# A change to a kernel

A Trainium2 kernel in raw Bass. Each change is traced through the code before it is run; then its result is given, and at the end why.

## The inputs

The reference program's inputs, by name, type and shape:

~~~text
x: float32 [64, 64, 256]
ctx_2048: float32 [64, 64, 256]
mask_BxS2_ff1: float32 [64, 64]
g_xattn: float32 [2]
g_ffn: float32 [2]
L0_xattn_Wq: float32 [64, 64]
L0_xattn_bq: float32 [64]
L0_xattn_Wk: float32 [64, 64]
L0_xattn_bk: float32 [64]
L0_xattn_Wv: float32 [64, 64]
L0_xattn_bv: float32 [64]
L0_xattn_Wo: float32 [64, 64]
L0_xattn_bo: float32 [64]
L0_ffn_router_w: float32 [256, 8]
L0_ffn_gate_proj: float32 [8, 256, 128]
L0_ffn_up_proj: float32 [8, 256, 128]
L0_ffn_down_proj: float32 [8, 128, 256]
L1_xattn_Wq: float32 [256, 256]
L1_xattn_bq: float32 [256]
L1_xattn_Wk: float32 [256, 256]
L1_xattn_bk: float32 [256]
L1_xattn_Wv: float32 [256, 256]
L1_xattn_bv: float32 [256]
L1_xattn_Wqf: float32 [64, 16]
L1_xattn_Wkf: float32 [64, 16]
L1_xattn_Wo: float32 [256, 256]
L1_xattn_bo: float32 [256]
L1_ffn_ln_w: float32 [256]
L1_ffn_ff_ln_w: float32 [256]
L1_ffn_wq: float32 [256, 2048]
L1_ffn_wk: float32 [256, 512]
L1_ffn_wv: float32 [256, 512]
L1_ffn_wo: float32 [2048, 256]
L1_ffn_wg: float32 [256, 16]
L1_ffn_w1: float32 [16, 256, 256]
L1_ffn_w3: float32 [16, 256, 256]
L1_ffn_w2: float32 [16, 256, 256]
~~~

## The kernel

This version passes the check below. Parts that the changes do not touch are left out, as marked.

~~~python
from contextlib import ExitStack
import numpy as np
import concourse.bass as bass
from concourse import mybir
fp32 = mybir.dt.float32
fp32r = mybir.dt.float32r
ALU = mybir.AluOpType
ACT = mybir.ActivationFunctionType
AX = mybir.AxisListType.X
BATCH, SEQ, DIM = 64, 64, 256
ROWS = BATCH * SEQ
PART = 128
TILES = ROWS // PART
EPS = 1e-5
class Tile:
    def __init__(self, k, c):
        self.k, self.c = k, c
        self.n = 2 * k + c
        self.slot = c % 2
        self.turn = k + c // 2
        self.live = not isinstance(k, int) or 0 <= self.n < TILES
    def plus(self, d):
        return Tile(self.k, self.c + d)
def past(eng, sem, count):
    if not (isinstance(count, int) and count <= 0):
        eng.wait_ge(sem, count)
# ... lines 27 to 42 left out
class Router:
    def __init__(self, nc, st, name, stage, h, c, EXPERTS, TOP, norm, GRP, slot=None, wk=None, expert=None, rows=None):
        sb = lambda n, s, d=fp32: st.enter_context(nc.sbuf_tensor(f"{name}_r_{n}", s, d))
# ... lines 46 to 67 left out
        self.slot = sb("slot", [PART, n, TOP], U32)[:] if slot is None else slot
# ... lines 69 to 71 left out
        self.const_in, self.zeroed, self.router_ready = sem("const_in"), sem("zeroed"), sem("router_ready")
# ... lines 73 to 81 left out
        for dst, src in ((self.router, c[self.stage + "_router"]), (self.tri, c["moe_tri"]), (self.ones, c["moe_ones"]),
                         (self.thr, c["moe_thr"]), (self.order, c["moe_order"])):
# ... lines 84 to 155 left out
    def choose(self, dve, first, tiles, graded):
        s = slice(first, first + tiles)
        E, route, ticks, top8, TOP = self.EXPERTS, self.route, self.ticks, self.top8, self.TOP
# ... lines 159 to 174 left out
    def rank(self, pe, out):
        E, n = self.EXPERTS, self.n
# ... lines 177 to 179 left out
        mm = pe.matmul(ranks, self.tri[:], self.picked[:], start=True, stop=False)
# ... lines 181 to 187 left out
    def place(self, dve):
        E, n, route, ticks, run, pad = self.EXPERTS, self.n, self.route, self.ticks, self.run, self.pad
# ... lines 190 to 197 left out
        now, d = 0, 1
        while d < E:
# ... lines 200 to 202 left out
            now, d = 1 - now, 2 * d
# ... lines 204 to 228 left out
    def weigh(self, dve):
        E, n, route, ticks, weight, wsum = self.EXPERTS, self.n, self.route, self.ticks, self.weight, self.wsum
# ... lines 231 to 278 left out
def stage_softmax_attention(nc, x_in, x_out, ctx, c):
    HEADS, GROUPS, KC, T, HALF, PAIRS = 16, 4, 8, 256, 2, 8
# ... lines 281 to 284 left out
    sb = lambda n, s, d=fp32: st.enter_context(nc.sbuf_tensor("soft_" + n, s, d))
    sem = lambda n: nc.alloc_semaphore("soft_" + n)
    with st:
# ... lines 288 to 308 left out
        packed, sums = sb("packed", [PART, 2, T]), sb("sums", [PART, 2, T])
        rsum, on = sb("rsum", [PART, T]), sb("on", [PART, 2, T])
# ... lines 311 to 313 left out
        ps = lambda n, w: st.enter_context(nc.psum_tensor("soft_" + n, [PART, w], fp32))
        p_a, p_b = ps("pa", 4 * T), ps("pb", 4 * T)
# ... lines 316 to 319 left out
        const_in, zeroed, gate_ready, shift_ready = sem("const_in"), sem("zeroed"), sem("gate"), sem("shift")
# ... lines 321 to 323 left out
        qk_ready, qkrot_ready, v_ready = sem("qk"), sem("qkrot"), sem("v")
# ... lines 325 to 330 left out
        rsum_ready, on_ready, wo_ready = sem("rsum"), sem("on"), sem("wo")
# ... lines 332 to 341 left out
        def pair(k):
            return k // 2, (2 * (k % 2), 2 * (k % 2) + 1)
        with nc.Block() as block:
# ... lines 345 to 393 left out
            def _(pool):
# ... lines 395 to 397 left out
                pool.memset(top[:].bitcast(fp32), 0.0).then_inc(zeroed, 1)
                pool.memset(vaug[:], 0.0).then_inc(zeroed, 1)
                pool.wait_ge(zeroed, 5)
                pool.memset(vaug[:, :, :, :, KC:2 * KC], 1.0).then_inc(zeroed, 1)
                pool.wait_ge(zeroed, 6)
                route.clear(pool)
                pool.wait_ge(rep_init, 1)
                for i in every:
# ... lines 406 to 428 left out
                    if live(n):
# ... lines 430 to 433 left out
                        pool.tensor_tensor(roped[:], by_cos[:], by_sin[:], ALU.add).then_inc(roped_ready, 1)
# ... lines 435 to 437 left out
                    if live(t):
                        pool.wait_ge(rsum_ready, t + 1)
                        past(pool, wo_ready, t - 1)
                        pool.tensor_tensor(on[:, t % 2, :], packed[:, t % 2, :], rsum[:], ALU.mult).then_inc(on_ready, 1)
# ... lines 442 to 447 left out
            def _(act):
                act.wait_ge(const_in, 16 * NCONST)
                act.wait_ge(zeroed, 6)
# ... lines 451 to 454 left out
                def exp(i, k):
                    if live(i):
                        act.wait_ge(b_ready, PAIRS * i + k + 1)
# ... lines 458 to 466 left out
                for i in every:
# ... lines 468 to 479 left out
                    if live(n) or live(i + 3):
                        act.wait_ge(v_ready, i + 4)
# ... lines 482 to 514 left out
            def _(dve):
                dve.wait_ge(const_in, 16 * NCONST)
                dve.wait_ge(zeroed, 6)
# ... lines 518 to 523 left out
                def rope(n, rotated):
# ... lines 525 to 529 left out
                    for s in range(2):
                        b = 2 * s + int(rotated)
                        dve.scalar_tensor_tensor(out=out[:, s * T:(s + 1) * T], in0=p_x[1][:, s * T:(s + 1) * T],
                                                 scalar=cols[:, b:b + 1], in1=table[:, s * T:(s + 1) * T],
                                                 op0=ALU.add, op1=ALU.mult).then_inc(done, 1)
                def maxima(i, at):
# ... lines 536 to 539 left out
                    dve.wait_ge(a_ready, PAIRS * n + k + 1)
# ... lines 541 to 546 left out
                for i in every:
# ... lines 548 to 566 left out
                    if live(new):
                        dve.wait_ge(rstd_ready, new + 1)
                        past(dve, qkrot_ready, new - 1)
                        dve.tensor_scalar(xn[:, new % 2, :], xt[:, new % RING, :], mv[:, 0:1], rstd[:],
                                          ALU.subtract, ALU.mult).then_inc(xn_ready, 1)
# ... lines 572 to 585 left out
                    if live(t):
                        dve.wait_ge(pack_in[t % 2], PACK * (t // 2 + 1))
                        past(dve, on_ready, t)
                        dve.reciprocal(rsum[:], sums[:, t % 2, :]).then_inc(rsum_ready, 1)
            @block.tensor
            def _(pe):
# ... lines 592 to 624 left out
                def values(i, g):
                    if not live(i):
                        return
                    pe.wait_ge(prob_ready, PAIRS * i + 2 * g + 2)
# ... lines 629 to 650 left out
                for i in every:
# ... lines 652 to 677 left out
                    if live(n):
                        pe.wait_ge(a_done, PAIRS * (n + 1))
# ... lines 680 to 686 left out
                    if mm is not None:
                        mm.then_inc(v_ready, 1)
# ... lines 689 to 694 left out
                    if live(t):
                        pe.wait_ge(on_ready, t + 1)
                        past(pe, sin_done, 2 * min(i + 5, TILES))
                        past(pe, y_ready, t)
                        pe.matmul(p_x[1][:, 0:T], w_out[:], on[:, t % 2, :], start=True, stop=True).then_inc(wo_ready, 1)
# ... lines 700 to 724 left out
def _layout_softmax_attention(a):
# ... lines 726 to 735 left out
    for r, at in enumerate(rows):
        w_out[r, 64 * (at // 64):64 * (at // 64) + 64] = Wo[:, at % 64]
    cols = np.zeros((128, 8), f)
    bq, bk, bo, bv = (np.asarray(a[f"L0_xattn_b{n}"]) for n in ("q", "k", "o", "v"))
# ... lines 740 to 746 left out
CHUNK = 512
CHUNKS = ROWS // CHUNK
def stage_experts(nc, name, x_in, x_out, w_gate, w_up, w_down, c, EXPERTS, HIDDEN, TOP, norm, skip=None):
    KC = DIM // PART
# ... lines 751 to 760 left out
    GROUPS = NEW // GRP
# ... lines 762 to 772 left out
    with st:
        def sb(n, s, d=fp32, of=st):
            return of.enter_context(nc.sbuf_tensor(f"{name}_{n}", s, d))
# ... lines 776 to 783 left out
        at = sb("at", [PART, 2, MC, PART])
# ... lines 785 to 797 left out
        bank = lambda n: st.enter_context(nc.psum_tensor(f"{name}_{n}", [PART, CHUNK], fp32))
        p_t, p_gu, p_at, p_y = ([bank(f"{n}{i}") for i in range(2)] for n in ("pt", "pgu", "pat", "py"))
# ... lines 800 to 815 left out
        with nc.Block() as block:
            @block.sync
            def _(sp):
# ... lines 819 to 832 left out
                for dst, src in zip((slot_id[:, 0:COUNT[0], :], wk[:, 0:COUNT[0], :], expert_of[:, 0:BLOCKS[0]]), c[name + "_tables"]):
                    sp.dma_start(dst, src).then_inc(table_in, 16)
# ... lines 835 to 952 left out
            def _(dve):
                sums = Ticks()
# ... lines 955 to 980 left out
                if norm == "layer":
# ... lines 982 to 984 left out
                    dve.tensor_scalar(wk[:], wk[:], gate[:], None, ALU.mult).then_inc(gated, 1)
                    dve.wait_ge(gated, 1)
                def combine(t):
# ... lines 988 to 990 left out
                    for k in range(TOP):
                        past(dve, added, sums.n if k else 0)
                        op = dve.scalar_tensor_tensor(out=row, in0=yg[:, t % 2, k, :], scalar=wk[:, t, k:k + 1], in1=row,
                                                      op0=ALU.mult, op1=ALU.add)
                        if norm == "layer" and k == TOP - 1:
                            op.then_inc(final, 1)
                        else:
                            op.then_inc(added, sums.one())
                    if norm == "rms":
                        dve.wait_ge(added, sums.n)
                        dve.scalar_tensor_tensor(out=row, in0=row, scalar=gate[:], in1=sk[:, t % SUMS, :],
                                                 op0=ALU.mult, op1=ALU.add).then_inc(final, 1)
                dve.wait_ge(table_in, 48)
                dve.wait_ge(gate_ready, 1)
                for b in range(-2, ALL + 1):
                    if b + 2 < ALL:
                        dve.wait_ge(xhi_ready, b + 3)
                        past(dve, gu_mm, b + 1)
                        dve.tensor_tensor(xt_lo[:, b % 2, :, :], p_t[b % 2][:, 0:DIM].rearrange("p (k t) -> p k t", k=KC),
                                          xt_hi[:, b % 2, :, :].bitcast(fp32), ALU.subtract).then_inc(xlo_ready, 1)
                    if 0 <= b + 1 < ALL:
                        dve.wait_ge(silu_ready, b + 2)
                        past(dve, at_mm, b)
                        dve.tensor_tensor(act_f[:, (b + 1) % 2, :], silu[:, (b + 1) % 2, :],
                                          p_gu[(b + 1) % 2][:, HIDDEN:W2], ALU.mult).then_inc(act_ready, 1)
                    if b >= 1:
# ... lines 1017 to 1019 left out
                        dve.tensor_copy(ys[:, n % 3, :], p_y[n % 2][:, 0:DIM]).then_inc(y_ready, 1)
# ... lines 1021 to 1026 left out
            def _(pe):
                pe.wait_ge(const_in, 32)
                for g in range(GROUPS):
                    for i in range(2):
                        past(pe, route.ht_ready, 2 * (g - 1) + i + 1)
                        route.turn(pe, GRP * g + 2 * i, 2, p_t[i], ident[:])
                    past(pe, route.score_out, g - 1)
                    route.grade(pe, g, GRP, p_y[g % 2], ht)
# ... lines 1035 to 1040 left out
                def turn_rows(b):
                    pe.wait_ge(xs_in[b % 3], 16 * (b // 3 + 1))
                    past(pe, xlo_ready, b - 1)
                    for k in range(KC):
                        mm = pe.transpose(p_t[b % 2][:, k * PART:(k + 1) * PART], xs[:, b % 3, k * PART:(k + 1) * PART],
# ... lines 1046 to 1064 left out
                def down(b, e):
                    pe.wait_ge(at_ready, b + 1)
                    past(pe, y_ready, b - 1)
                    for m in range(MC):
                        mm = pe.matmul(p_y[b % 2][:, 0:DIM], at[:, b % 2, m, :],
# ... lines 1070 to 1096 left out
def stage_linear_attention(nc, x_in, x_out, ctx, c):
    KC, TPC, HEADS, HC, F = 2, CHUNK // PART, 16, 16, 64
    PAIRS, HALF = HEADS // 2, 4
    E = HC + 1
    WQ, WK, WV, WFQ, WFK, WEND = 0, 512, 1024, 1536, 2048, 2560
    st = ExitStack()
    sb = lambda n, s, d=fp32: st.enter_context(nc.sbuf_tensor(f"la_{n}", s, d))
    sem = lambda n: nc.alloc_semaphore(f"la_{n}")
    with st:
# ... lines 1106 to 1109 left out
        bv, bo = sb("bv", [PART, DIM]), sb("bo", [PART, DIM])
        gate, half_neg = sb("gate", [PART, 1]), sb("half_neg", [PART, TPC])
        rows = sb("rows", [PART, 2, 2, TPC, DIM])
        stats, mv = sb("stats", [PART, TPC, 6]), sb("mv", [PART, TPC, 2])
        var_eps, rstd = sb("var_eps", [PART, TPC]), sb("rstd", [PART, TPC])
        hn = sb("hn", [PART, TPC, DIM])
        t_hi, t_lo = (sb(n, [PART, 2, 2, KC, CHUNK], fp32r) for n in ("t_hi", "t_lo"))
        qk_hi, qk_lo = (sb(n, [PART, 2, 4, CHUNK], fp32r) for n in ("qk_hi", "qk_lo"))
        qf = sb("qf", [PART, 2, PAIRS, CHUNK])
        kf = sb("kf", [PART, 2, HEADS * F])
        vb = sb("vb", [PART, 2, PAIRS, 2, 2, E])
        kv = sb("kv", [PART, 2, PAIRS, 2, 2, E])
        den, rden = sb("den", [PART, HALF, 2]), sb("rden", [PART, HALF, 2])
        on, o_t = sb("on", [PART, 2, DIM]), sb("o_t", [PART, 2, DIM])
        xr, y, xo = sb("xr", [PART, 2, DIM]), sb("y", [PART, DIM]), sb("xo", [PART, 2, DIM])
        bank = lambda n: st.enter_context(nc.psum_tensor(f"la_{n}", [PART, CHUNK], fp32))
        p_t, p_k, p_v, p_kv, p_q, p_y = (bank(n) for n in ("ptt", "pk", "pv", "pkv", "pq", "py"))
        p_p = [bank(f"pp{i}") for i in range(2)]
        const_in, zeroed, gate_ready = sem("const_in"), sem("zeroed"), sem("gate")
        whi_ready, wlo_ready = sem("whi"), sem("wlo")
        in_s = [sem(f"in{i}") for i in range(2)]
        xr_s = [sem(f"xr{i}") for i in range(2)]
        stat, var_ready, rstd_ready, hn_ready = sem("stat"), sem("var"), sem("rstd"), sem("hn")
        t_ready, thi_ready, tlo_ready = sem("t"), sem("thi"), sem("tlo")
        qk_mm, qkhi_ready, qklo_ready, qf_mm, qf_ready = sem("qk_mm"), sem("qkhi"), sem("qklo"), sem("qf_mm"), sem("qf")
        kf_mm, kf_ready, v_mm, v_ready = sem("kf_mm"), sem("kf"), sem("v_mm"), sem("v")
        kv_mm, kv_low, kv_high = sem("kv_mm"), sem("kv_low"), sem("kv_high")
        q_mm, den_ready, on_ready = sem("q_mm"), sem("den"), sem("on")
        ot_mm, ot_ready, y_mm, y_ready, xo_ready = sem("ot_mm"), sem("ot"), sem("y_mm"), sem("y"), sem("xo")
        held = sem("held")
        stored = [sem(f"stored{i}") for i in range(2)]
# ... lines 1141 to 1152 stand in the diff
                self.ch, self.t = ch.plus(t // TPC), t % TPC
                self.live = live(self.ch)
                self.n = TPC * self.ch.n + self.t
                self.slot = self.t % 2
# ... lines 1157 to 1160 left out
        TRANSPOSE, QK, QF = (1, TPC, 1), (5, 4, 2), (0, PAIRS, 2)
        with nc.Block() as block:
            @block.sync
            def _(sp):
                for dst, name in ((raw, "la_w"), (w_out, "la_w_out"), (ident, "ident"), (cols, "la_cols"),
                                  (mask, "la_mask"), (bv, "la_bv"), (bo, "la_bo")):
                    sp.dma_start(dst[:], c[name]).then_inc(const_in, 16)
                def load(ch):
                    for k, src in enumerate((x_in, ctx)):
                        sp.dma_start(rows[:, ch.slot, k, :, :],
                                     src[bass.ds(ch.n * TPC, TPC)].rearrange("t p d -> p t d")).then_inc(in_s[ch.slot], 16)
                load(Tile(0, 0))
                load(Tile(0, 1))
                def chunk_step(ch):
                    after = ch.plus(2)
                    if live(after) and after.c >= 2:
                        hold(sp, t_ready, TPC * (ch.n + 1), held)
                        load(after)
                    for t in range(TPC):
                        r = Row(ch, t - 4)
                        if r.live:
                            sp.dma_start(xr[:, r.slot, :], x_in[r.n]).then_inc(xr_s[r.slot], 16)
                            hold(sp, xo_ready, r.n + 1, held)
                            sp.dma_start(x_out[r.n], xo[:, r.slot, :]).then_inc(stored[r.slot], 16)
                program(sp, chunk_step)
                for s in range(2):
                    sp.wait_ge(stored[s], 16 * TILES // 2)
            @block.gpsimd
            def _(pool):
                pool.memset(half_neg[:], -0.5).then_inc(zeroed, 1)
                pool.memset(vb[:], 0.0).then_inc(zeroed, 1)
# ... lines 1192 to 1198 stand in the diff
                        pool.wait_ge(var_ready, new.n + 1)
                        pool.tensor_tensor(rstd[:], var_eps[:], half_neg[:], ALU.pow).then_inc(rstd_ready, 1)
                program(pool, chunk_step)
            @block.scalar
            def _(act):
# ... lines 1204 to 1206 left out
                def chunk_step(ch):
                    new = ch.plus(1)
                    for t in range(TPC):
                        r = Row(ch, t - 1)
                        for half in range(2):
                            if r.live:
                                n = 2 * r.n + half
# ... lines 1214 to 1220 stand in the diff
                                act.activation(t_hi[:, new.slot, :, :, m * PART:(m + 1) * PART],
                                               p_t[:].rearrange("p (x k t) -> p x k t", x=2, k=KC), ACT.Copy
                                               ).then_inc(thi_ready, 1)
                            for m in due(t, half, *QK) if live(new) else ():
                                act.wait_ge(qk_mm, 4 * new.n + m + 1)
                                act.activation(qk_hi[:, new.slot, m, :], p_p[m % 2][:], ACT.Identity,
                                               bias=cols[:, m:m + 1]).then_inc(qkhi_ready, 1)
                            for m in due(t, half, *QF) if live(ch) else ():
                                act.wait_ge(qf_mm, PAIRS * ch.n + m + 1)
                                act.activation(qf[:, ch.slot, m, :], p_p[m % 2][:], ACT.Relu).then_inc(qf_ready, 1)
                        r = Row(ch, t - 3)
                        if r.live:
                            act.wait_ge(ot_mm, r.n + 1)
                            past(act, y_mm, r.n - 1)
                            act.activation(o_t[:, r.slot, :], p_y[:, 0:DIM], ACT.Copy).then_inc(ot_ready, 1)
                program(act, chunk_step)
            @block.vector
            def _(dve):
                dve.wait_ge(const_in, 16 * 7)
                dve.wait_ge(whi_ready, 1)
                dve.tensor_tensor(w_lo[:], raw[:], w_hi[:].bitcast(fp32), ALU.subtract).then_inc(wlo_ready, 1)
                dve.wait_ge(gate_ready, 1)
                dve.wait_ge(zeroed, 5)
                def statistics(ch):
                    dve.wait_ge(in_s[ch.slot], 32 * (ch.turn + 1))
                    for t in range(TPC):
                        dve.bn_stats(stats[:, t, :], rows[:, ch.slot, 0, t, :]).then_inc(stat, 1)
                    hold(dve, stat, 2 * TPC * ch.n + TPC, held)
                    for t in range(TPC):
# ... lines 1250 to 1252 left out
                def normalise(ch):
                    dve.wait_ge(rstd_ready, ch.n + 1)
                    past(dve, t_ready, TPC * ch.n)
                    for t in range(TPC):
                        dve.tensor_scalar(hn[:, t, :], rows[:, ch.slot, 0, t, :], mv[:, t, 0:1], rstd[:, t:t + 1],
                                          ALU.subtract, ALU.mult).then_inc(hn_ready, 1)
                def chunk_step(ch):
                    new = ch.plus(1)
                    for t in range(TPC):
                        now, r1, r2, r4 = Row(ch, t), Row(ch, t - 1), Row(ch, t - 2), Row(ch, t - 4)
                        for half in range(2):
                            if now.live:
                                dve.wait_ge(kf_mm, 2 * now.n + half + 1)
                                past(dve, kv_mm, 2 * (now.n - 1))
                                dve.tensor_scalar(kf[:, now.slot, half * CHUNK:(half + 1) * CHUNK], p_k[:], 0.0,
                                                  mask[:, bass.ds(now.n, 1)], ALU.max, ALU.mult).then_inc(kf_ready, 1)
                            if r1.live:
                                n = 2 * r1.n + half
# ... lines 1271 to 1283 stand in the diff
                            if t == 0 and live(new):
                                (statistics, normalise)[half](new)
                            for m in due(t, half, *TRANSPOSE) if live(new) else ():
                                dve.wait_ge(thi_ready, TPC * new.n + m + 1)
                                at = slice(m * PART, (m + 1) * PART)
                                dve.tensor_tensor(t_lo[:, new.slot, :, :, at],
                                                  p_t[:].rearrange("p (x k t) -> p x k t", x=2, k=KC),
                                                  t_hi[:, new.slot, :, :, at].bitcast(fp32), ALU.subtract
                                                  ).then_inc(tlo_ready, 1)
                            for m in due(t, half, *QK) if live(new) else ():
                                dve.wait_ge(qkhi_ready, 4 * new.n + m + 1)
                                dve.scalar_tensor_tensor(out=qk_lo[:, new.slot, m, :], in0=p_p[m % 2][:],
                                                         scalar=cols[:, m:m + 1],
                                                         in1=qk_hi[:, new.slot, m, :].bitcast(fp32),
                                                         op0=ALU.add, op1=ALU.subtract).then_inc(qklo_ready, 1)
                            if r4.live and half == 1:
# ... lines 1300 to 1302 left out
                                dve.tensor_tensor(y[:], p_y[:, DIM:2 * DIM], bo[:], ALU.add).then_inc(y_ready, 1)
                                dve.wait_ge(y_ready, r4.n + 1)
                                dve.wait_ge(xr_s[r4.slot], 16 * (r4.turn + 1))
                                dve.scalar_tensor_tensor(out=xo[:, r4.slot, :], in0=y[:], scalar=gate[:],
                                                         in1=xr[:, r4.slot, :], op0=ALU.mult, op1=ALU.add).then_inc(xo_ready, 1)
                            if r2.live:
                                n = 2 * r2.n + half
# ... lines 1310 to 1327 stand in the diff
                pe.wait_ge(const_in, 16 * 7)
                pe.wait_ge(wlo_ready, 1)
                pe.wait_ge(zeroed, 5)
                def products(out, pairs):
                    todo = [xy for lh, ll, rh, rl in pairs for xy in ((lh, rh), (lh, rl), (ll, rh))]
                    for n, (x, y) in enumerate(todo):
                        mm = pe.matmul(out, x, y, start=(n == 0), stop=(n == len(todo) - 1))
                    return mm
                def output(r):
                    pe.wait_ge(ot_ready, r.n + 1)
                    past(pe, y_ready, r.n)
                    for k in range(KC):
                        mm = pe.matmul(p_y[:, DIM:2 * DIM], o_t[:, r.slot, k * PART:(k + 1) * PART],
                                       w_out[:, k, :], start=(k == 0), stop=(k == KC - 1))
                    mm.then_inc(y_mm, 1)
                def chunk_step(ch):
                    new = ch.plus(1)
                    for t in range(TPC):
                        now, r1, r2, r3, r4 = (Row(ch, t - d) for d in range(5))
                        for half in range(2):
                            if now.live:
                                past(pe, kf_ready, 2 * now.n + half)
                                if t == 0 and half == 0:
                                    pe.wait_ge(qklo_ready, 4 * (ch.n + 1))
                                tok = slice(t * PART, (t + 1) * PART)
                                products(p_k[:], [(qk_hi[:, ch.slot, 2 + half, tok], qk_lo[:, ch.slot, 2 + half, tok],
                                                   w_hi[:, WFK:WFK + CHUNK], w_lo[:, WFK:WFK + CHUNK])]
                                         ).then_inc(kf_mm, 1)
                            if r1.live:
                                if half == 0:
                                    pe.wait_ge(v_ready, 2 * (r1.n + 1))
                                pe.wait_ge(kf_ready, 2 * r1.n + half + 1)
                                past(pe, kv_low, 2 * r1.n + half)
# ... lines 1361 to 1370 stand in the diff
                                tok = slice(t * PART, (t + 1) * PART)
                                products(p_v[:, 0:DIM], [(t_hi[:, ch.slot, 1, k, tok], t_lo[:, ch.slot, 1, k, tok],
                                                          w_hi[:, WV + k * DIM:WV + (k + 1) * DIM],
                                                          w_lo[:, WV + k * DIM:WV + (k + 1) * DIM])
                                                         for k in range(KC)]).then_inc(v_mm, 1)
                            for m in due(t, half, *TRANSPOSE) if live(new) else ():
# ... lines 1377 to 1380 left out
                                for k in range(KC):
                                    at = slice(k * PART, (k + 1) * PART)
                                    pe.transpose(p_t[:, k * PART:(k + 1) * PART], hn[:, m, at], ident[:])
                                    mm = pe.transpose(p_t[:, DIM + k * PART:DIM + (k + 1) * PART],
                                                      rows[:, new.slot, 1, m, at], ident[:])
                                mm.then_inc(t_ready, 1)
                            for m in due(t, half, *QF) if live(ch) else ():
                                if m >= 2:
                                    pe.wait_ge(qf_ready, PAIRS * ch.n + m - 1)
                                at = WFQ + (m % HALF) * PART
                                products(p_p[m % 2][:], [(w_hi[:, at:at + PART], w_lo[:, at:at + PART],
                                                          qk_hi[:, ch.slot, m // HALF, :],
                                                          qk_lo[:, ch.slot, m // HALF, :])]).then_inc(qf_mm, 1)
                            for m in due(t, half, *QK) if live(new) else ():
                                if m == 0:
                                    pe.wait_ge(tlo_ready, TPC * (new.n + 1))
                                if m < 2:
                                    past(pe, qf_ready, PAIRS * new.n)
# ... lines 1399 to 1406 left out
                            if half == 0 and r4.live:
                                output(r4)
                            if r2.live:
                                if half == 0 and r2.t == 0:
# ... lines 1411 to 1426 stand in the diff
                                mm = pe.transpose(p_y[:, k * PART:(k + 1) * PART],
                                                  on[:, r3.slot, k * PART:(k + 1) * PART], ident[:])
                            mm.then_inc(ot_mm, 1)
                program(pe, chunk_step)
def _layout_linear_attention(a):
    f = np.float32
    wq, wk, wv, wo = (np.asarray(a[f"L1_xattn_W{n}"]) for n in "qkvo")
    bq, bk, bv, bo = (np.asarray(a[f"L1_xattn_b{n}"]) for n in "qkvo")
# ... lines 1435 to 1446 left out
    return {"la_w": np.ascontiguousarray(np.concatenate([block(wq.T), block(wk.T), block(wv.T)] + feats, 1)),
            "la_w_out": np.ascontiguousarray(wo.T.reshape(2, PART, DIM).transpose(1, 0, 2)),
            "la_cols": cols, "la_mask": mask, "la_bv": np.tile(bv, (PART, 1)), "la_bo": np.tile(bo, (PART, 1)),
            "ident": np.eye(PART, dtype=f)}
QHEADS, KVHEADS, HD, RQ = 32, 8, 64, 4
def stage_causal_attention(nc, x_in, z_out, c):
    KC, PAIRS, TPC, M5 = 2, 4, CHUNK // PART, RQ + 1
# ... lines 1454 to 1457 left out
    UNITS = CHUNKS * PAIRS
    STEPS = 2 * UNITS
    SPC = 2 * PAIRS
    st = ExitStack()
    sb = lambda n, s, d=fp32: st.enter_context(nc.sbuf_tensor(f"ca_{n}", s, d))
    sem = lambda n: nc.alloc_semaphore(f"ca_{n}")
    with st:
        w_hi, w_lo = (sb(n, [PART, WEND], fp32r) for n in ("w_hi", "w_lo"))
        ident, ident_r = sb("ident", [PART, PART]), sb("ident_r", [PART, PART], fp32r)
        mask, mask_r = sb("mask", [PART, SEQ]), sb("mask_r", [PART, SEQ], fp32r)
        cos_q, sin_q, cos_k, sin_k = (sb(n, [PART, SEQ]) for n in ("cos_q", "sin_q", "cos_k", "sin_k"))
# ... lines 1469 to 1481 left out
        top, sums, rsum = (sb(n, [PART, 16]) for n in ("top", "sums", "rsum"))
# ... lines 1483 to 1485 left out
        bank = lambda n, w=1: st.enter_context(nc.psum_tensor(f"ca_{n}", [PART, w * CHUNK], fp32))
        p_s, p_p, p_t = bank("ps", 2), bank("pp"), bank("p_t")
        p_o, p_y = [bank(f"po{i}") for i in range(2)], [bank(f"py{i}") for i in range(2)]
        const_in, zeroed, const_r = sem("const_in"), sem("zeroed"), sem("const_r")
# ... lines 1490 to 1495 left out
        pp_ready, qf_ready, cos_done, sin_done = sem("pp"), sem("qf"), sem("cos"), sem("sin")
        swapped = [sem(f"swap{i}") for i in range(2)]
        qk_ready, v_mm, v_ready = sem("qk"), sem("v_mm"), sem("v")
# ... lines 1499 to 1502 left out
        pv_ready, othi_ready, otlo_ready = sem("pv"), sem("othi"), sem("otlo")
# ... lines 1504 to 1531 left out
        def fresh(n, place):
            ch, j = step_of(n)
            return ch + 1 if j == place and 0 <= ch + 1 < CHUNKS else None
# ... lines 1535 to 1539 left out
        with nc.Block() as block:
            @block.sync
            def _(sp):
# ... lines 1543 to 1560 left out
                for n in steps:
# ... lines 1562 to 1569 left out
                    if j < 2 and 0 <= ch < CHUNKS:
                        sp.wait_ge(v_ready, TPC * ch + 2 * j + 2)
# ... lines 1572 to 1584 left out
                for h in range(2):
                    sp.wait_ge(stored[h], 16 * CHUNKS)
                route.finish(sp)
            @block.gpsimd
            def _(pool):
                pool.memset(half_neg[:], -0.5).then_inc(zeroed, 1)
                pool.wait_ge(zeroed, 1)
# ... lines 1592 to 1595 left out
                def add(u, m):
# ... lines 1597 to 1601 left out
                for n in steps:
                    now = projected(n)
# ... lines 1604 to 1623 left out
            def _(act):
# ... lines 1625 to 1639 left out
                def turned(n, t):
                    if live(n):
                        act.wait_ge(pt_mm, 2 * n + t + 1)
                        past(act, pv_ready, n)
                        act.activation(pt[:, t, :], p_t[:], ACT.Copy).then_inc(pt_ready, 1)
                for n in steps:
                    now = projected(n)
# ... lines 1647 to 1658 left out
                    if j < 2 and 0 <= ch < CHUNKS:
                        for t in (2 * j, 2 * j + 1):
# ... lines 1661 to 1664 left out
                            act.activation(v[:, t, :], p_p[:], ACT.Copy).then_inc(v_ready, 1)
# ... lines 1666 to 1702 left out
            def _(dve):
# ... lines 1704 to 1719 left out
                def statistics(ch, norm):
# ... lines 1721 to 1732 left out
                    if norm == 2:
                        dve.tensor_tensor(var_eps[:], mv[:, :, 0], mv[:, :, 0], ALU.mult).then_inc(square, 1)
                        dve.wait_ge(square, 2 * ch + 1)
                        dve.tensor_tensor(var_eps[:], var_eps[:], var, ALU.add).then_inc(square, 1)
# ... lines 1737 to 1739 left out
                def normalise(ch):
                    dve.wait_ge(rstd_ready, 2 * ch + 1)
                    for t in range(TPC):
                        rows = z[:, ch % ZB, t, :]
                        dve.tensor_scalar(rows, rows, mv[:, t, 0:1], rstd[:, t:t + 1],
                                          ALU.subtract, ALU.mult).then_inc(z_ready, 1)
                def rope(u, m, swapped_halves):
                    p = M5 * u + m
                    s = p % 2
                    if swapped_halves:
                        dve.wait_ge(swapped[s], 64 * (p // 2 + 1))
                        src, tab, out, done = q_swap[:, s, :], (sin_q, sin_k), q_swap[:, s, :], sin_done
                    else:
                        dve.wait_ge(qf_ready, p + 1)
                        src, tab, out, done = q_f[:, s, :], (cos_q, cos_k), qk[:, u % 2, m, :], cos_done
                        if m == 0:
                            past(dve, s_ready, 2 * (u - 1))
                    dve.tensor_tensor(out.rearrange("p (b s) -> p b s", s=SEQ), src.rearrange("p (b s) -> p b s", s=SEQ),
                                      tab[int(m == RQ)][:].unsqueeze(1).to_broadcast([PART, CHUNK // SEQ, SEQ]),
                                      ALU.mult).then_inc(done, 1)
                for n in steps:
                    ch, j = step_of(n)
                    now = projected(n)
# ... lines 1763 to 1774 left out
                    if live(n):
                        dve.wait_ge(prob_ready, n + 1)
                        dve.tensor_reduce(sums[:], groups(sm[:, n % 2, :]), AX, ALU.add).then_inc(sum_ready, 1)
                        dve.wait_ge(sum_ready, n + 1)
                        past(dve, pn_ready, n)
                        dve.reciprocal(rsum[:], sums[:]).then_inc(rsum_ready, 1)
# ... lines 1781 to 1830 left out
            def _(pe):
# ... lines 1832 to 1838 left out
                def project(u, m):
# ... lines 1840 to 1848 left out
                    if m == 0 and kp == 2:
                        pe.wait_ge(v_ready, TPC * ch + 2)
                    if m == RQ - 1 and kp == 2:
                        pe.wait_ge(v_ready, TPC * ch + 4)
# ... lines 1853 to 1858 left out
                def project_values(ch, t):
                    if t % 2 == 0:
                        pe.wait_ge(qf_ready, M5 * (PAIRS * ch + 2) + (0, 3)[t // 2])
                    else:
                        pe.wait_ge(v_ready, TPC * ch + t)
                    tok = slice(t * PART, (t + 1) * PART)
# ... lines 1865 to 1868 left out
                def score(n):
# ... lines 1870 to 1876 left out
                    for t in range(2):
                        for r in range(RQ):
                            at = (t * RQ + r) * SEQ
                            for s in range(2):
                                for b in range(2):
                                    rows, tok = slice(HD * s, HD * s + HD), (2 * h + t) * PART + b * SEQ
# ... lines 1883 to 1907 left out
                def values(n):
# ... lines 1909 to 1914 left out
                    if n % SPC < 2:
                        pe.wait_ge(v_ready, TPC * ch + 2 * h + 2)
# ... lines 1917 to 1928 left out
                def project_out(n, t):
# ... lines 1930 to 1937 left out
                    tok = slice(t * PART, (t + 1) * PART)
# ... lines 1939 to 1945 left out
                for n in steps:
                    now = projected(n)
# ... lines 1948 to 1976 left out
                    if r is not None:
                        past(pe, pt_ready, 2 * n)
                        pe.wait_ge(qf_ready, M5 * (PAIRS * (r + 2) + 1))
# ... lines 1980 to 1993 left out
    half = HD // 2
# ... lines 1995 to 2042 left out
~~~

## The check

Each version is built for the chip and then run in the instruction-level simulator with its race detector on. The run must end, and the outputs must be finite and agree with the reference within bounds. A version can fail by a data race, a semaphore race, a deadlock, NaN or inf, wrong values, a read of memory that it has not written, or a refusal by the build. The simulator fills memory that was never written with NaN and refuses most reads of bytes that still belong to an earlier tile. The race detector takes semaphore waits and drains, with what follows from them, as order. Queue order serves between TensorE's matmuls and transposes, except in the row-tile case below; on another engine it does not order a compute instruction's write after an earlier compute instruction's read, whatever the distance. It also counts as data races, when nothing orders them, two engines on one PSUM bank and 32-partition quadrant, reads included; two matmuls from different row tiles of one tiling mode into one bank and quadrant; and two Pool instructions in which different Q7 cores both read or both write the same 16 partitions, the cores being counted from each operand's start partition. A wait on an engine's compute instruction covers its earlier compute instructions. Most reads of SBUF or PSUM bytes last written under another tensor's name are refused, padding included.

## Change 1, to the kernel above

~~~diff
--- before.py
+++ after.py
@@ -1141,12 +1141,7 @@
         def live(ch):
             return not isinstance(ch.k, int) or 0 <= ch.n < CHUNKS
         def program(eng, chunk_step):
-            for n in range(-1, 2):
-                chunk_step(Tile(0, n))
-            with eng.Fori(0, (CHUNKS - 4) // 2) as k:
-                chunk_step(Tile(k, 2))
-                chunk_step(Tile(k, 3))
-            for n in range(CHUNKS - 2, CHUNKS + 1):
+            for n in range(-1, CHUNKS + 1):
                 chunk_step(Tile(0, n))
         class Row:
             def __init__(self, ch, t):
@@ -1192,7 +1187,7 @@
                 pool.memset(kv[:], 0.0).then_inc(zeroed, 1)
                 pool.wait_ge(zeroed, 3)
                 for b in range(2):
-                    pool.memset(vb[64 * b:64 * b + 64, :, :, b, :, HC:E], 1.0).then_inc(zeroed, 1)
+                    pool.memset(vb[64 * b:64 * b + 64, :, :, :, b, HC:E], 1.0).then_inc(zeroed, 1)
                 def chunk_step(ch):
                     new = ch.plus(1)
                     if live(new):
@@ -1214,7 +1209,7 @@
                                 act.wait_ge(kv_mm, n + 1)
                                 past(act, q_mm, n - 3)
                                 act.activation(kv[0:F, r.slot, HALF * half:HALF * half + HALF, :, 0, :],
-                                               p_kv[0:F, 0:HALF * 4 * E].rearrange("p (a b h e) -> p a b h e", a=HALF, b=2, h=2)[:, :, :, 0, :],
+                                               p_kv[0:F, 0:HALF * 2 * E].rearrange("p (a b e) -> p a b e", a=HALF, b=2),
                                                ACT.Copy).then_inc(kv_low, 1)
                             for m in due(t, half, *TRANSPOSE) if live(new) else ():
                                 act.wait_ge(t_ready, TPC * new.n + m + 1)
@@ -1271,13 +1266,13 @@
                                 dve.wait_ge(kv_mm, n + 1)
                                 past(dve, q_mm, n - 3)
                                 dve.tensor_copy(kv[F:PART, r1.slot, HALF * half:HALF * half + HALF, :, 1, :],
-                                                p_kv[F:PART, 0:HALF * 4 * E].rearrange("p (a b h e) -> p a b h e", a=HALF, b=2, h=2)[:, :, :, 1, :]
+                                                p_kv[F:PART, 0:HALF * 2 * E].rearrange("p (a b e) -> p a b e", a=HALF, b=2)
                                                 ).then_inc(kv_high, 1)
                             if now.live and half == 0:
                                 dve.wait_ge(v_mm, now.n + 1)
                                 for b in range(2):
                                     p = slice(64 * b, 64 * b + 64)
-                                    dve.tensor_tensor(vb[p, now.slot, :, b, :, 0:HC],
+                                    dve.tensor_tensor(vb[p, now.slot, :, :, b, 0:HC],
                                                       p_v[p, 0:DIM].rearrange("p (a h e) -> p a h e", a=PAIRS, h=2),
                                                       bv[p].rearrange("p (a h e) -> p a h e", a=PAIRS, h=2), ALU.add
                                                       ).then_inc(v_ready, 1)
@@ -1310,18 +1305,14 @@
                                 dve.wait_ge(q_mm, n + 1)
                                 if half == 0:
                                     past(dve, ot_mm, r2.n - 1)
-                                batches = [(slice(64 * b, 64 * b + 64), p_q[64 * b:64 * b + 64, 0:HALF * 4 * E].rearrange(
-                                    "p (a b h e) -> p a b h e", a=HALF, b=2, h=2)[:, :, b, :, :]) for b in range(2)]
-                                for p, src in batches:
-                                    dve.tensor_scalar_add(den[p, :, :], src[:, :, :, HC], 1e-8).then_inc(den_ready, 1)
-                                dve.wait_ge(den_ready, 3 * n + 2)
+                                sums = p_q[:, 0:HALF * 2 * E].rearrange("p (a h e) -> p a h e", a=HALF, h=2)
+                                dve.tensor_scalar_add(den[:], sums[:, :, :, HC], 1e-8).then_inc(den_ready, 1)
+                                dve.wait_ge(den_ready, 2 * n + 1)
                                 dve.reciprocal(rden[:], den[:]).then_inc(den_ready, 1)
-                                dve.wait_ge(den_ready, 3 * n + 3)
-                                for p, src in batches:
-                                    dve.tensor_tensor(on[p, r2.slot, half * PART:(half + 1) * PART].rearrange("p (a h e) -> p a h e", a=HALF, h=2),
-                                                      src[:, :, :, 0:HC],
-                                                      rden[p, :, :].unsqueeze(3).to_broadcast([64, HALF, 2, HC]),
-                                                      ALU.mult).then_inc(on_ready, 1)
+                                dve.wait_ge(den_ready, 2 * n + 2)
+                                dve.tensor_tensor(on[:, r2.slot, half * PART:(half + 1) * PART].rearrange("p (a h e) -> p a h e", a=HALF, h=2),
+                                                  sums[:, :, :, 0:HC], rden[:].unsqueeze(3).to_broadcast([PART, HALF, 2, HC]),
+                                                  ALU.mult).then_inc(on_ready, 1)
                 program(dve, chunk_step)
             @block.tensor
             def _(pe):
@@ -1361,10 +1352,11 @@
                                 past(pe, kv_high, 2 * r1.n + half)
                                 for a in range(HALF):
                                     pair = HALF * half + a
-                                    mm = pe.matmul(p_kv[:, a * 4 * E:(a + 1) * 4 * E],
-                                                   kf[:, r1.slot, pair * PART:(pair + 1) * PART],
-                                                   vb[:, r1.slot, pair, :, :, :].rearrange("p b h e -> p (b h e)"),
-                                                   start=True, stop=True)
+                                    for h in range(2):
+                                        at = pair * PART + F * h
+                                        mm = pe.matmul(p_kv[F * h:F * (h + 1), a * 2 * E:(a + 1) * 2 * E], kf[:, r1.slot, at:at + F],
+                                                       vb[:, r1.slot, pair, h, :, :].rearrange("p b e -> p (b e)"),
+                                                       start=True, stop=True, tile_position=(0, F * h))
                                 mm.then_inc(kv_mm, 1)
                             if now.live and half == 0:
                                 past(pe, v_ready, 2 * now.n)
@@ -1411,16 +1403,18 @@
                                     pe.wait_ge(qf_ready, PAIRS * (r2.ch.n + 1))
                                 pe.wait_ge(kv_low, 2 * r2.n + half + 1)
                                 pe.wait_ge(kv_high, 2 * r2.n + half + 1)
-                                past(pe, on_ready, 2 * (2 * r2.n + half))
+                                past(pe, on_ready, 2 * r2.n + half)
                                 for a in range(HALF):
                                     pair = HALF * half + a
-                                    mm = pe.matmul(p_q[:, a * 4 * E:(a + 1) * 4 * E],
-                                                   qf[:, r2.ch.slot, pair, r2.t * PART:(r2.t + 1) * PART],
-                                                   kv[:, r2.slot, pair, :, :, :].rearrange("p b h e -> p (b h e)"),
-                                                   start=True, stop=True)
+                                    for b in range(2):
+                                        at = r2.t * PART + SEQ * b
+                                        mm = pe.matmul(p_q[SEQ * b:SEQ * (b + 1), a * 2 * E:(a + 1) * 2 * E],
+                                                       qf[:, r2.ch.slot, pair, at:at + SEQ],
+                                                       kv[:, r2.slot, pair, b, :, :].rearrange("p h e -> p (h e)"),
+                                                       start=True, stop=True, tile_position=(0, SEQ * b))
                                 mm.then_inc(q_mm, 1)
                         if r3.live:
-                            pe.wait_ge(on_ready, 4 * (r3.n + 1))
+                            pe.wait_ge(on_ready, 2 * (r3.n + 1))
                             past(pe, ot_ready, r3.n)
                             past(pe, y_ready, r3.n)
                             for k in range(KC):
~~~

### Trace

1. The diff, hunk by hunk.
- `program`: three loops, one of them `eng.Fori`, become one Python loop over `range(-1, CHUNKS + 1)`. It drives all five engines.
- Pool memset: the ones go to `vb[..., :, b, HC:E]`, so the axes of `vb` after the pair are now (h, b, e). `zeroed`.
- Scalar: the `kv` low copy reads `p_kv[0:F, 0:136]` as (a b e). `kv_low`.
- Vector: the `kv` high copy likewise on `p_kv[F:PART]`; the `vb` write indexes b on the fifth axis. `kv_high`, `v_ready`.
- Vector: `den`, `rden` and `on` are computed once over 128 partitions. `den_ready` goes from 3 to 2 per step, `on_ready` from 2 to 1.
- PE kv: two 64-column matmuls per pair, `tile_position=(0, F * h)`.
- PE q: two 64-column matmuls per pair, `tile_position=(0, SEQ * b)`; the `on_ready` waits are renumbered.

2. The unrolled loop. CHUNKS = 4096/512 = 8. The old order was -1, 0, 1; then k = 0, 1 with c = 2, 3, giving n = 2, 3, 4, 5; then 6, 7, 8. The new one is -1..8, the same ten steps. `Tile(0, 4)` has n = 4, slot 0, turn 2; `Tile(1, 2)` had n = 4, slot 0, turn 1 + 1 = 2. `Tile(0, 5)` has slot 1, turn 2, and so had `Tile(1, 3)`. The chunk identities are unchanged.

3. Does the load guard still load each chunk once? `if live(after) and after.c >= 2`: n = -1 gives c = 1, skipped, since `load(Tile(0, 1))` stands before it. n = 0..5 loads chunks 2..7; n = 6 gives 8, not live. Each slot receives four loads, and `statistics` of chunk 7 waits `32 * (3 + 1)` = 128 on `in_s[1]`, which is 4 × 32. The bodies of `hold` and parts of `Row` are left out; their calls take integer counts, as the old prologue and epilogue calls did. Nothing is lost with the loop construct in the printed lines.

4. The `vb` layout. `vb` has shape [PART, 2, PAIRS, 2, 2, E], and both inner axes have size 2, so a mix-up would raise no shape error. Writers: the zero memset, waited on through `pool.wait_ge(zeroed, 3)`; then ones at `vb[64 * b:..., :, :, :, b, HC:E]`, that is (slot, pair, h, b, 16). The vector write `vb[p, now.slot, :, :, b, 0:HC]` has shape [64, 8, 2, 16] on axes (pair, h, e), matching `p_v` as "p (a h e)". The reader is `vb[:, r1.slot, pair, h, :, :]`, columns (b, e), 34 wide and contiguous. All three agree on (h, b). Rows of batch b stay zero in the other batch's 17 columns, so batches remain apart. `zeroed` still totals 3 + 2 = 5.

Reuse of a `vb` slot: row n overwrites the slot of row n-2. Earlier in the same half the vector engine does `past(dve, kv_mm, 2 * (now.n - 1))`, which covers row n-2's matmuls.

5. The kv matmul values. For pair 0, h = 1: stationary `kf[:, slot, 64:128]` is [128 tokens, 64 features], moving is [128, 34], output is `p_kv[64:128, a*34:(a+1)*34]`. Rows h·64 + f now hold head h only, with columns (b, e). The old output had columns (b, h', e), of which only h' = h was kept. The scalar copy takes `p_kv[0:F, 0:136]`, viewed [64, 4, 2, 17], into `kv[0:F, slot, 4 pairs, :, 0, :]`, which is [64, 4, 2, 17] with axes (pair, b, e). The vector copy does the same with head index 1. The other-head blocks of `kv` remain zero from the Pool memset. All 136 columns are written for a = 0..3 before they are read.

6. Is the tile position legal? K is 128, starting at partition 0, so row 0; the output starts at partition 0 or 64, so column 0 or 64. The Trainium skill, in its TensorE page, requires the tile position to match the operands' start partitions, at 0/32/64/96; this does. The output is fp32 within one 2 KiB bank, 136 × 4 = 544 bytes. Whether the builder wants a further keyword is not visible in the printed lines.

7. Can two column tiles in one bank collide or clear each other? Both use row tile 0, so the row-tile conflict does not arise. They write quadrants 0-1 and 2-3. `start=True` clears bits over the bank in those quadrants; per the skill's PSUM page it clears bits and not data, and every matmul here is a complete group, so the a = 1 start cannot damage a = 0's result. Nothing accumulates later.

8. Ordering around `p_kv`. `mm.then_inc(kv_mm, 1)` hangs on the last matmul (a = 3, h = 1); MATMULs complete in program order, so it covers the eight. Readers wait `kv_mm, n + 1`. The next half waits on `kv_low` and `kv_high` at `2 * r1.n + half`, so neither reader is still in the bank. Scalar reads quadrants 0-1 and vector quadrants 2-3, so they do not conflict.

9. The q matmul. For b = 1: stationary `qf[:, slot, pair, t*128+64 : +64]` has [128 features, 64 tokens], moving `kv[:, slot, pair, 1, :, :]` is (h e), 34 columns, output `p_q[64:128, ...]`. Row 64 + s is batch 1's token s with batch 1's kv: what the old code selected by `[:, :, b, :, :]`. The off-head zeros in `kv` keep heads apart in the 128-row contraction. `kv_low` and `kv_high` waits remain for both halves, and reuse of `kv` is held by `past(..., q_mm, n - 3)`, covering step n-4.

10. `den_ready` by hand. n = 0: add gives 1, wait 1; reciprocal gives 2, wait 2. n = 1: add 3, wait 2·1 + 1 = 3; reciprocal 4, wait 4. n = 63: waits 127 and 128. All increments are from the vector engine and each wait needs every preceding one, so no other increment can meet it.

11. `on_ready` by hand. Each n adds 1. PE before q step n waits `2 * r2.n + half` = n, so `on` of n-1 is done before `p_q` is overwritten; n = 0 is skipped by `past`. The transpose waits `2 * (r3.n + 1)`: row 0 needs 2, row 31 needs 64. The total is 64. No cycle: q step n needs only `on` n-1.

12. Rewrites of `den` and `rden` without a direct wait? `den` at n overwrites what reciprocal n-1 read; the vector engine waited `den_ready` 2n for that reciprocal. `rden` at n overwrites what the `on` multiply of n-1 read. The vector engine waits `q_mm, n + 1`, and PE issued that step after `on_ready` reached n, so the read is finished. The `on` slot is held by `past(dve, ot_mm, r2.n - 1)` at half 0, covering row n-2.

13. Operand shapes: `sums[:, :, :, HC]` is [128, 4, 2], as `den` is; `rden` broadcasts to [128, 4, 2, 16]; `on` viewed "(a h e)" is the same. Each vector instruction has one PSUM input, and the partitions start at 0 for `den`, `rden` and `on`.

14. Weighing. No fault was met. The riskiest new access is the `rden` rewrite together with `p_q` reuse under the renumbered counts; `past(pe, on_ready, 2 * r2.n + half)` closes both. The remaining doubt lies in the builder's treatment of `tile_position` on fp32 operands. The forecast is that the version should pass.

Verdict before the run: it passes the check (chance of passing: 89 in 100).

### Result

The version passed the check. It also gave the right result on a Trainium2 chip.

## Why change 1 passed

A near version failed with a data race:

~~~text
PsumBankConflict: PSUM bank conflict (core 0): DVE READ(la_pb1) and the earlier PE WRITE(la_pb1) both use PSUM bank 5, partitions 0-31, and nothing orders them: the earlier instruction is PE instruction #4469 and engine DVE is only synchronized with PE instructions through #4456.
Prior Instruction I-18813 :  PE Matmult out=[dt.float32@la_pb1_set+136:[[512, 64], [1, 17]]] in=[dt.float32@la_kv_set+34816:[[544, 64], [1, 17]], dt.float32@la_qf_set+524288:[[8192, 64], [1, 64]]] start_tensor_calc=True stop_tensor_calc=True tile_size=(64, 64) tile_position=(64, 0) 
[cut]
~~~

From that version to this one (the hunks that bear on the fault; 6 others are left out):

~~~diff
--- before.py
+++ after.py
@@ -1118,14 +1118,11 @@
         qf = sb("qf", [PART, 2, PAIRS, CHUNK])
         kf = sb("kf", [PART, 2, HEADS * F])
-        vb = sb("vb", [PART, 2, PAIRS, 2, E])
-        kv = sb("kv", [PART, 2, PAIRS, 2, E])
+        vb = sb("vb", [PART, 2, PAIRS, 2, 2, E])
+        kv = sb("kv", [PART, 2, PAIRS, 2, 2, E])
         den, rden = sb("den", [PART, HALF, 2]), sb("rden", [PART, HALF, 2])
         on, o_t = sb("on", [PART, 2, DIM]), sb("o_t", [PART, 2, DIM])
         xr, y, xo = sb("xr", [PART, 2, DIM]), sb("y", [PART, DIM]), sb("xo", [PART, 2, DIM])
         bank = lambda n: st.enter_context(nc.psum_tensor(f"la_{n}", [PART, CHUNK], fp32))
-        p_t, p_k, p_v, p_y = (bank(n) for n in ("ptt", "pk", "pv", "py"))
-        p_b = [bank(f"pb{n}") for n in range(2)]
-        per_pair = lambda b, at, half: p_b[b][:, at + HALF * E * half:at + HALF * E * (half + 1)].rearrange("p (a e) -> p a e", e=E)
-        KV, QS = 0, PAIRS * E
+        p_t, p_k, p_v, p_kv, p_q, p_y = (bank(n) for n in ("ptt", "pk", "pv", "pkv", "pq", "py"))
         p_p = [bank(f"pp{i}") for i in range(2)]
         const_in, zeroed, gate_ready = sem("const_in"), sem("zeroed"), sem("gate")
@@ -1265,12 +1266,15 @@
                                 dve.wait_ge(kv_mm, n + 1)
                                 past(dve, q_mm, n - 3)
-                                dve.tensor_copy(kv[:, r1.slot, HALF * half:HALF * half + HALF, 1, :], per_pair(1, KV, half)
+                                dve.tensor_copy(kv[F:PART, r1.slot, HALF * half:HALF * half + HALF, :, 1, :],
+                                                p_kv[F:PART, 0:HALF * 2 * E].rearrange("p (a b e) -> p a b e", a=HALF, b=2)
                                                 ).then_inc(kv_high, 1)
                             if now.live and half == 0:
                                 dve.wait_ge(v_mm, now.n + 1)
-                                dve.tensor_tensor(vb[:, now.slot, :, :, 0:HC],
-                                                  p_v[:, 0:DIM].rearrange("p (a h e) -> p a h e", a=PAIRS, h=2),
-                                                  bv[:].rearrange("p (a h e) -> p a h e", a=PAIRS, h=2), ALU.add
-                                                  ).then_inc(v_ready, 1)
+                                for b in range(2):
+                                    p = slice(64 * b, 64 * b + 64)
+                                    dve.tensor_tensor(vb[p, now.slot, :, :, b, 0:HC],
+                                                      p_v[p, 0:DIM].rearrange("p (a h e) -> p a h e", a=PAIRS, h=2),
+                                                      bv[p].rearrange("p (a h e) -> p a h e", a=PAIRS, h=2), ALU.add
+                                                      ).then_inc(v_ready, 1)
                             if t == 0 and live(new):
                                 (statistics, normalise)[half](new)
@@ -1350,14 +1353,12 @@
                                 for a in range(HALF):
                                     pair = HALF * half + a
-                                    for b in range(2):
-                                        for h in range(2):
-                                            tok, feat = slice(64 * b, 64 * b + 64), slice(64 * h, 64 * h + 64)
-                                            mm = pe.matmul(p_b[b][feat, KV + pair * E:KV + (pair + 1) * E],
-                                                           kf[tok, r1.slot, pair * PART + 64 * h:pair * PART + 64 * h + 64],
-                                                           vb[tok, r1.slot, pair, h, :], start=True, stop=True,
-                                                           tile_position=(64 * b, 64 * h))
+                                    for h in range(2):
+                                        at = pair * PART + F * h
+                                        mm = pe.matmul(p_kv[F * h:F * (h + 1), a * 2 * E:(a + 1) * 2 * E], kf[:, r1.slot, at:at + F],
+                                                       vb[:, r1.slot, pair, h, :, :].rearrange("p b e -> p (b e)"),
+                                                       start=True, stop=True, tile_position=(0, F * h))
                                 mm.then_inc(kv_mm, 1)
                             if now.live and half == 0:
-                                past(pe, v_ready, now.n)
+                                past(pe, v_ready, 2 * now.n)
                                 tok = slice(t * PART, (t + 1) * PART)
                                 products(p_v[:, 0:DIM], [(t_hi[:, ch.slot, 1, k, tok], t_lo[:, ch.slot, 1, k, tok],
@@ -1403,18 +1404,16 @@
                                 pe.wait_ge(kv_low, 2 * r2.n + half + 1)
                                 pe.wait_ge(kv_high, 2 * r2.n + half + 1)
-                                past(pe, on_ready, 2 * (2 * r2.n + half))
+                                past(pe, on_ready, 2 * r2.n + half)
                                 for a in range(HALF):
                                     pair = HALF * half + a
-                                    for h in range(2):
-                                        for b in range(2):
-                                            feat, tok = slice(64 * h, 64 * h + 64), slice(64 * b, 64 * b + 64)
-                                            at = r2.t * PART + 64 * b
-                                            mm = pe.matmul(p_b[h][tok, QS + pair * E:QS + (pair + 1) * E],
-                                                           qf[feat, r2.ch.slot, pair, at:at + 64],
-                                                           kv[feat, r2.slot, pair, b, :], start=True, stop=True,
-                                                           tile_position=(64 * h, 64 * b))
+                                    for b in range(2):
+                                        at = r2.t * PART + SEQ * b
+                                        mm = pe.matmul(p_q[SEQ * b:SEQ * (b + 1), a * 2 * E:(a + 1) * 2 * E],
+                                                       qf[:, r2.ch.slot, pair, at:at + SEQ],
+                                                       kv[:, r2.slot, pair, b, :, :].rearrange("p h e -> p (h e)"),
+                                                       start=True, stop=True, tile_position=(0, SEQ * b))
                                 mm.then_inc(q_mm, 1)
                         if r3.live:
-                            pe.wait_ge(on_ready, 4 * (r3.n + 1))
+                            pe.wait_ge(on_ready, 2 * (r3.n + 1))
                             past(pe, ot_ready, r3.n)
                             past(pe, y_ready, r3.n)
~~~

The riskiest place is PSUM around the kv copy and the q matmul, because these two steps overlap. In one half, PE issues the q matmuls of row `r2` while the vector engine may still copy the kv product of row `r1`. The q waits (`kv_low`, `kv_high` at `2 * r2.n + half + 1`) name `r2`, not that copy.

The near version kept parts of both products in each of two banks: `KV, QS = 0, PAIRS * E` are the column offsets inside `p_b[0]` and `p_b[1]` alike. The message's PE write to `la_pb1` at +136 is QS = 8 × 17, pair 0, and `tile_position=(64, 0)` gives h = 1, b = 0. The DVE read is not named; it is likely the `tensor_copy` of `per_pair(1, KV, half)`, since the sums reads wait on `q_mm`.

Disjoint columns do not help. The rule, from the message and the skill's PSUM page alike, is that two engines on one bank and quadrant collide, reads included.

This version names `p_kv` and `p_q` as separate banks, so the overlap is harmless. Within each bank the waits order the engines: `past(pe, kv_high, 2 * r1.n + half)` (with `kv_low`) for `p_kv`, and `past(pe, on_ready, 2 * r2.n + half)` for `p_q`. The banks were already separate in the kernel before change 1.

The trace in hindsight. The forecast was right. Steps 8 and 11 decided it by ordering `p_kv` and `p_q` each within its bank; no step set a copy from one against a matmul into the other, which only the separate banks make safe.

Step 11, "needs only `on` n-1", is false: q step n also waits `kv_low` and `kv_high` at n + 1, and `qf_ready` at the first row of a chunk. None of these closes a cycle. Step 13, "Each vector instruction has one PSUM input", is false for `dve.reciprocal(rden[:], den[:])`, which has none.

Step 3 leaned on the left-out bodies of `hold` and part of `Row`. The result settles steps 6 and 14's doubt over `tile_position` on fp32 operands.

To carry over. When matmul outputs are moved or retiled in PSUM, list for each bank and quadrant every engine that touches it in overlapping pipeline stages, because disjoint columns do not separate a reader from a matmul; a wait, a different bank or a different quadrant must.
